# A change to a kernel

A Trainium2 kernel in raw Bass. Each change is traced through the code before it is run; then its result is given, and at the end why.

## The inputs

From the reference program:

~~~python
kernel_name = 'mk_decoder_postln_d1_seqx_r4_9ef18f'
~~~

The reference program's inputs, by name, type and shape:

~~~text
x: float32 [16, 128, 256]
ctx_1024: float32 [16, 128, 256]
L0_attn_wq_lin: float32 [256, 256]
L0_attn_bq_lin: float32 [256]
L0_attn_wk_lin: float32 [256, 256]
L0_attn_bk_lin: float32 [256]
L0_attn_wv_lin: float32 [256, 256]
L0_attn_bv_lin: float32 [256]
L0_attn_wq_loc: float32 [256, 256]
L0_attn_bq_loc: float32 [256]
L0_attn_wk_loc: float32 [256, 256]
L0_attn_bk_loc: float32 [256]
L0_attn_wv_loc: float32 [256, 256]
L0_attn_bv_loc: float32 [256]
L0_attn_wo: float32 [256, 256]
L0_attn_bo: float32 [256]
L0_attn_wg1: float32 [768, 256]
L0_attn_bg1: float32 [256]
L0_attn_wg2: float32 [256, 256]
L0_attn_bg2: float32 [256]
L0_attn_rel_bias: float32 [129, 16]
L0_attn_ln_g: float32 [256]
L0_attn_ln_b: float32 [256]
L0_xattn_Wq: float32 [256, 256]
L0_xattn_Wk: float32 [256, 256]
L0_xattn_Wv: float32 [256, 256]
L0_xattn_Wo: float32 [256, 256]
L0_ffn_router_weight: float32 [32, 256]
L0_ffn_router_bias: float32 [32]
L0_ffn_gate_w: float32 [32, 128, 256]
L0_ffn_up_w: float32 [32, 128, 256]
L0_ffn_down_w: float32 [32, 256, 128]
L0_ffn_shared_gate_w: float32 [256, 256]
L0_ffn_shared_up_w: float32 [256, 256]
L0_ffn_shared_down_w: float32 [256, 256]
~~~

## The kernel

This version passes the check below. Parts that the changes do not touch are left out, as marked.

~~~python
from contextlib import ExitStack
import concourse.bass as bass
import numpy as np
from concourse import mybir
F32 = mybir.dt.float32
F16 = mybir.dt.float16
ALU = mybir.AluOpType
ACT = mybir.ActivationFunctionType
AX_X = mybir.AxisListType.X
U32 = mybir.dt.uint32
P = 128
D = 256
KT = D // P
NB = 16
# ... lines 15 to 20 left out
NE = 32
NGRP = 4
EG = NE // NGRP
TOPK = 4
# ... lines 25 to 30 stand in the diff
BLOCKS = CAP // P
NDEST = NB * P * TOPK
RW = D + 2
# ... lines 34 to 38 left out
TAB_STEPS = 19
# ... lines 40 to 44 left out
C_SG, C_SU, C_SD = 1024, 1280, 1536
# ... lines 46 to 53 left out
W_PIECES = [(0, c * WCHUNK, WCHUNK) for c in (*FIRST_PIECES, *range(NPROJ, W1COLS // WCHUNK))] + [(1, c, 228) for c in range(0, W2COLS, 228)]
# ... lines 55 to 58 left out
def wait(eng, sem, value):
    if not isinstance(value, int) or value > 0:
        eng.wait_ge(sem, value)
def live(n, count=NB):
    return 0 <= n < count
def unrolled(lag, step, count=NB):
# ... lines 65 to 72 stand in the diff
            k = order.index(use) if use in order else 0
            while use in order and i + k // len(order) >= 0:
# ... lines 75 to 81 stand in the diff
    es = ExitStack()
    with es:
        def sb(name, shape, dt=F32, st=es):
            return st.enter_context(nc.sbuf_tensor(name, shape, dt))
        stage_sems = []
        def sem(name):
            stage_sems.append(nc.alloc_semaphore(name=name))
            return stage_sems[-1]
        banks = [es.enter_context(nc.psum_tensor(f"bank{i}", [P, 512], F32)) for i in range(8)]
        xs = sb("xs", [P, NB, D])
# ... lines 92 to 98 left out
        padrow = sb("padrow", [P, RW], U32)
# ... lines 100 to 110 left out
        x_rows = nc.dram_tensor("x_rows", ((NE * BLOCKS + 1) * P, RW), U32, kind="Internal").ap()
# ... lines 112 to 115 left out
        with ExitStack() as st:
# ... lines 117 to 123 left out
            rows = s1("rows", [P, 4 * D])
# ... lines 125 to 179 left out
            LAGS = {"T": 0, "Z2": 8, "P0": 5, "PJ3": 4, "P1": 5, "Z1": 7, "S0": 4, "S1": 4, "P2": 5, "KV0": 5, "KV1": 5, "P3": 5,
                    "TT": 6, "PJ5": 3, "PJ1": 3, "NUM": 5, "WO": 10, "PJ4": 2, "S2": 4, "S3": 4, "PJ2": 3}
            ORDERS = [["PJ3", "S1", "S2"],
# ... lines 183 to 212 left out
            with nc.Block() as block:
                @block.sync
                def _(sp):
                    def piece(c):
                        t, col, width = W_PIECES[c]
# ... lines 218 to 238 left out
                def _(pool):
# ... lines 240 to 248 left out
                    def low_part(c):
                        t, col, width = W_PIECES[c]
# ... lines 251 to 364 left out
                def _(act):
                    def high_part(c):
                        t, col, width = W_PIECES[c]
                        act.wait_ge(w_in[c % WB], 16 * (c // WB + 1))
                        act.activation(w_parts[0][t][:, :, col:col + width], wst[:, c % WB, :, 0:width], ACT.Copy).then_inc(w_hi_done, 1)
                    for c in range(3):
                        t, col, width = W_PIECES[c]
# ... lines 372 to 420 left out
                    def exps(n, g):
                        if live(n):
                            act.wait_ge(sc_part[g], (GH - 1) * (n + 1))
                            act.wait_ge(sc_rd[g], n + 1)
                            for j in range(GH):
                                done = act.activation(sc[:, g, j], sc[:, g, j], ACT.Exp, bias=mn[:, n % 2, g, j:j + 1], scale=-1.0)
# ... lines 427 to 494 left out
                def _(dve):
                    def low_part(c):
                        t, col, width = W_PIECES[c]
# ... lines 498 to 627 left out
                    def x1(n):
# ... lines 629 to 661 left out
                def _(pe):
# ... lines 663 to 665 left out
                    def scores(n, g):
                        if live(n):
# ... lines 668 to 673 left out
                            for m in range(KT):
                                for t, (qq, kk) in enumerate(((q_hi, k_hi), (q_hi, k_lo), (q_lo, k_hi))):
                                    for j in (g, g + 1):
                                        r = slice(32 * j, 32 * j + 32)
                                        done = pe.matmul(sc_bank[j][:, m * 2 * P:(m + 1) * 2 * P], qq[r, s, m],
# ... lines 679 to 759 left out
                    def gate1(n):
                        if live(n):
# ... lines 762 to 766 left out
                            for m in range(KT):
                                t = 0
                                for w, hp in ((w_hi, 0), (w_lo, 0), (w_hi, 1)):
                                    for k in range(6):
                                        part = (lwT_hi, lwT_lo)[hp][:, s, k] if k < 4 else hT[:, n, hp, k - 4]
                                        col = C_WG1 + (k // 2) * D + m * P
# ... lines 773 to 829 left out
        c.sem, c.banks, c.x_rows, c.y_rows = sem, banks, x_rows, y_rows
        c.xs, c.xT, c.w_hi, c.w_lo = xs, hT, w2_hi, w2_lo
        c.ident, c.par, c.neghalf = ident, par, neghalf
        c.tri, c.rbias = sb("tri", [P, P]), sb("rbias", [P, NE])
        c.ones = sb("ones", [P, P])
        c.we_hi, c.we_lo = ([sb(f"{name}{j}", [P, 1 + j // 4, NE * EI], F16) for j in range(5)] for name in ("we_hi", "we_lo"))
        c.first, c.count = sb("first", [P, NE]), sb("count", [P, NE])
# ... lines 837 to 842 stand in the diff
        nc.clear_and_free_semaphores(stage_sems[kept:])
        nc.all_engine_barrier()
        expert_layer(nc, c, consts, out)
class Shared:
    pass
def chain(eng, sem, per, n):
    done = [0]
    def link(instruction):
        done[0] += 1
        instruction.then_inc(sem, 1)
        eng.wait_ge(sem, per * n + done[0])
# ... lines 854 to 857 left out
def cross_attention(nc, c, ctx_t, experts, consts, rbias_d, out):
    sem, banks, xs, w_hi, w_lo, ident, par, neghalf = c.sem, c.banks, c.xs, c.w_hi, c.w_lo, c.ident, c.par, c.neghalf
    ctx_tiles = ctx_t.rearrange("(k p) (b t) -> p k b t", p=P, t=P)
    shared = c
    with ExitStack() as st:
        def s2(name, shape, dt=F32):
            return st.enter_context(nc.sbuf_tensor(name, shape, dt))
# ... lines 865 to 872 stand in the diff
        xk_lo = s2("xk_lo", [P, 2, KT, 2, P], F16)
        xv_hi = s2("xv_hi", [P, 2, NH, HD + 1], F16)
        xv_lo = s2("xv_lo", [P, 2, NH, HD + 1], F16)
# ... lines 876 to 884 left out
        xmv = s2("xmv", [P, 2, 2])
        xvar = s2("xvar", [P, 2, 1])
        xrstd = s2("xrstd", [P, 2, 1])
# ... lines 888 to 907 stand in the diff
            return room[u][:, 0:D].rearrange("p (k t) -> p k t", k=KT)
        def of_heads(u):
            return room[u][:, 0:D].rearrange("p (h d) -> p h d", h=NH)
# ... lines 911 to 914 left out
        rows4 = s2("rows4", [P, RR, TOPK, RW], U32)
# ... lines 916 to 958 left out
        def pair(parts, piece, n):
            return parts[piece][:, :, 2 * n * EI:(2 * n + 2) * EI]
        def arrived(piece):
# ... lines 962 to 967 stand in the diff
                sp.dma_start(shared.tri[:], consts[:, P:2 * P]).then_inc(rc_in, 16)
                sp.dma_start(shared.first[:], consts[:, 2 * P:2 * P + NE]).then_inc(rc_in, 16)
                sp.dma_start(dest_f[:].rearrange("p n k -> p (n k)"), consts[:, 2 * P + 2 * NE + 1:]).then_inc(rc_in, 16)
                sp.dma_start(shared.rbias[:], rbias_d.rearrange("(a n) -> a n", a=1).broadcast_to([P, NE])).then_inc(rc_in, 16)
                def context(n):
                    if live(n):
                        wait(sp, clo_r, n - 1)
                        sp.dma_start(cst[:, n % 2], ctx_tiles[:, :, n]).then_inc(ctx_in[n % 2], 16)
                def expert(n, k):
                    if live(n):
                        wait(sp, we_lo_done[k], len(PIECES[k]) * n)
                        sp.dma_start(east[:, k], experts[:, n, k]).then_inc(we_in[k], 16)
                def spread_rows(n):
                    if live(n):
                        q = n % RR
                        sp.wait_ge(xhl_lo, n + 1)
                        wait(sp, shared.scattered[q], 16 * TOPK * (n // RR))
                        sp.dma_start(rows4[:, q, :, 0:D], xhl[:, n % 4].bitcast(U32).rearrange("p s d -> p (s d)").unsqueeze(1).to_broadcast([P, TOPK, D])
                                     ).then_inc(spread[q], 16)
                for i in range(NB + 7):
                    expert(i - 2, 0)
# ... lines 989 to 994 stand in the diff
                             (grep[:], PAD), (cand[:, :, NE:], PAD), (crep[:], PAD)):
                    pool.memset(t, v).then_inc(ones_set, 1)
                def c_low(n):
                    if live(n):
                        pool.wait_ge(chi_r, n + 1)
                        wait(pool, filled["XPK"], n - 1)
                        wait(pool, filled["XPV"], n - 1)
                        pool.tensor_tensor(c_lo[:, n % 2], cst[:, n % 2], c_hi[:, n % 2], ALU.subtract).then_inc(clo_r, 1)
                def x1_low(n):
                    if live(n):
                        pool.wait_ge(x1hi_r, n + 1)
                        pool.tensor_tensor(x1[:, n % 2, 1], xs[:, n], x1[:, n % 2, 0], ALU.subtract).then_inc(x1lo_r, 1)
# ... lines 1007 to 1012 left out
                def ao_low(n):
                    if live(n):
                        pool.wait_ge(aohi_r, n + 1)
                        pool.tensor_tensor(aox[:, n % 2, 1], ao[:, n % 2], aox[:, n % 2, 0], ALU.subtract).then_inc(aolo_r, 1)
                def pow_(n):
                    if live(n):
# ... lines 1019 to 1021 left out
                        pool.tensor_scalar(xvar[:, s], xmv[:, s, 1:2], LN_EPS, None, ALU.add).then_inc(xln_var, 1)
                        pool.wait_ge(xln_var, n + 1)
                        pool.tensor_tensor(xrstd[:, s], xvar[:, s], neghalf[:], ALU.pow).then_inc(xln_rstd, 1)
                def xhl_low(n):
                    if live(n):
                        pool.wait_ge(xhl_hi, n + 1)
                        pool.tensor_tensor(xhl[:, n % 4, 1], xs[:, n], xhl[:, n % 4, 0], ALU.subtract).then_inc(xhl_lo, 1)
# ... lines 1029 to 1050 left out
            def _(act):
# ... lines 1052 to 1078 left out
                def xq_high(n):
                    if live(n):
                        act.wait_ge(filled["XPQ"], n + 1)
                        wait(act, xsc_ps[NG - 1], n - 1)
                        act.activation(xq_hi[:, n % 2], features("XPQ"), ACT.Copy, scale=-QK_SCALE).then_inc(xqhi_r, 1)
                def xv_high(n):
                    if live(n):
                        act.wait_ge(filled["XPV"], n + 1)
                        wait(act, xpv_ps, NG * (n - 1))
                        act.activation(xv_hi[:, n % 2, :, 0:HD], of_heads("XPV"), ACT.Copy).then_inc(xvhi_r, 1)
                def exps(n, g):
                    if live(n):
                        act.wait_ge(xmn_r[g], n + 1)
                        wait(act, xpT_ps[g], n)
                        for j in range(GH):
                            done = act.activation(scx[:, g, j], sc_bank[g][:, j * P:(j + 1) * P], ACT.Exp, bias=mnx[:, n % 2, g, j:j + 1],
                                                  scale=-1.0)
                        done.then_inc(xsc_exp[g], 1)
                def pT_high(n, g):
                    if live(n):
                        act.wait_ge(xpT_ps[g], n + 1)
                        wait(act, xpv_ps, NG * n + g - 1)
                        act.activation(pTx_hi[:, g % 2], pT_bank[g][:].rearrange("p (h k) -> p h k", h=GH), ACT.Copy).then_inc(xpThi_r[g], 1)
                def ao_high(n):
                    if live(n):
                        act.wait_ge(xpv_rd, n + 1)
                        wait(act, filled["XT2"], n - 1)
                        act.activation(aox[:, n % 2, 0], ao[:, n % 2], ACT.Copy).then_inc(aohi_r, 1)
                def aT_(n):
                    if live(n):
                        act.wait_ge(filled["XT2"], n + 1)
                        wait(act, filled["XWO"], n - 1)
                        act.activation(aT[:, n % 2], flipped("XT2"), ACT.Copy).then_inc(emptied["XT2"], 1)
                def xhl_high(n):
                    if live(n):
# ... lines 1114 to 1116 left out
                        act.activation(xhl[:, n % 4, 0], xs[:, n], ACT.Copy).then_inc(xhl_hi, 1)
                def x2T_(n):
                    if live(n):
                        act.wait_ge(filled["TX"], n + 1)
                        act.activation(shared.xT[:, n], flipped("TX"), ACT.Copy).then_inc(emptied["TX"], 1)
                def logits_exp(n):
                    if live(n):
# ... lines 1124 to 1132 stand in the diff
                    aT_(i - 6)
                    x1_high(i)
                    logits_exp(i - 7)
# ... lines 1136 to 1141 left out
                    pT_high(i - 4, 0)
                    xhl_high(i - 6)
                    pT_high(i - 4, 1)
# ... lines 1145 to 1151 stand in the diff
                dve.wait_ge(ones_set, 7)
                dve.tensor_copy(shared.count[:], shared.first[:]).then_inc(count_set, 1)
                dve.wait_ge(count_set, 1)
# ... lines 1155 to 1159 left out
                def p_low(n, g):
                    if live(n):
                        dve.wait_ge(xpThi_r[g], n + 1)
                        wait(dve, xpv_ps, NG * n + g - 1)
                        dve.tensor_tensor(pTx_lo[:, g % 2], pT_bank[g][:].rearrange("p (h k) -> p h k", h=GH), pTx_hi[:, g % 2],
                                          ALU.subtract).then_inc(xpT_rd[g], 1)
                def xk_low(n):
                    if live(n):
                        wait(dve, xsc_ps[NG - 1], n - 1)
                        dve.wait_ge(xkhi_r, 2 * (n + 1))
                        for b in range(2):
                            dve.scalar_tensor_tensor(xk_lo[:, n % 2, :, b], features("XPK"), par[:, b:b + 1], xk_hi[:, n % 2, :, b],
                                                     ALU.mult, ALU.subtract).then_inc(emptied["XPK"], 1)
                def xq_low(n):
                    if live(n):
                        dve.wait_ge(xqhi_r, n + 1)
                        dve.scalar_tensor_tensor(xq_lo[:, n % 2], features("XPQ"), -QK_SCALE, xq_hi[:, n % 2], ALU.mult, ALU.subtract
                                                 ).then_inc(emptied["XPQ"], 1)
                def xv_low(n):
                    if live(n):
                        dve.wait_ge(xvhi_r, n + 1)
                        dve.tensor_tensor(xv_lo[:, n % 2, :, 0:HD], of_heads("XPV"), xv_hi[:, n % 2, :, 0:HD], ALU.subtract).then_inc(emptied["XPV"], 1)
# ... lines 1182 to 1186 left out
                def ao_(n):
                    if live(n):
                        dve.wait_ge(xpv_rec, n + 1)
                        wait(dve, aolo_r, n - 1)
                        dve.tensor_tensor(ao[:, n % 2].rearrange("p (h d) -> p h d", h=NH), o_heads[:, :, 0:HD],
                                          rsx[:, n % 2].unsqueeze(2).to_broadcast([P, NH, HD]), ALU.mult).then_inc(xpv_rd, 1)
# ... lines 1193 to 1205 left out
                        dve.tensor_scalar(xs[:, n], room["XWO"][:, 0:D], xmv[:, s, 0:1], xrstd[:, s], ALU.subtract, ALU.mult).then_inc(x2_ready, 1)
# ... lines 1207 to 1252 left out
                def places(n):
                    if live(n):
# ... lines 1255 to 1258 left out
                        dve.tensor_tensor(shared.count[:], room["CN"][:, NE:2 * NE], shared.count[:], ALU.add).then_inc(emptied["CN"], 1)
                        link(dve.tensor_tensor(ykey[:, s], slots[:, s], selc[:, s], ALU.mult))
                        dve.wait_ge(emptied["CN"], n + 1)
                def slots_(n):
                    if live(n):
# ... lines 1264 to 1266 left out
                        link(dve.tensor_scalar(slot_ix[:, n], y8[:, s, 0:TOPK], -1.0, None, ALU.add))
                        wait(dve, shared.scattered[z], 16 * TOPK * (n // RR))
                        link(dve.tensor_copy(rows4[:, z, :, D:D + 1], dest_f[:, n].unsqueeze(2)))
                def payload(n):
                    if live(n):
                        s, z = n % 2, n % RR
                        link = chain(dve, pay_step, PAY_STEPS, n)
                        link(dve.tensor_tensor(wpick[:, s], ykey[:, s].unsqueeze(1).to_broadcast([P, TOPK, NE]),
# ... lines 1275 to 1289 stand in the diff
                    slots_(i - 5)
                    mins(i - 1, 2)
                    groups(i - 4)
# ... lines 1293 to 1302 left out
            def _(pe):
# ... lines 1304 to 1306 left out
                W = (w_hi, w_lo)
                C = (c_hi, c_lo)
                def products(u, lhs, rhs, tiles, width, first=True):
                    for m in range(tiles):
                        t = 0
                        for x_, y_ in ((0, 0), (0, 1), (1, 0)):
                            for k in range(KT):
                                last = pe.matmul(room[u][:, m * width:(m + 1) * width], lhs(x_, k, m), rhs(y_, k, m),
                                                 start=first and t == 0, stop=t == 5)
                                t += 1
                    last.then_inc(filled[u], 1)
# ... lines 1318 to 1322 left out
                def x1_T(n):
                    if live(n):
                        wait_turn(pe, "XT", n)
# ... lines 1326 to 1342 left out
                def scores(n, g):
                    if live(n):
# ... lines 1345 to 1349 left out
                        for m in range(KT):
                            for t, (qq, kk) in enumerate(((xq_hi, xk_hi), (xq_hi, xk_lo), (xq_lo, xk_hi))):
                                for j in (g, g + 1):
                                    r = slice(32 * j, 32 * j + 32)
                                    done = pe.matmul(sc_bank[j][:, m * 2 * P:(m + 1) * 2 * P], qq[r, s, m],
# ... lines 1355 to 1376 left out
                def ao_T(n):
                    if live(n):
                        wait_turn(pe, "XT2", n)
                        pe.wait_ge(aolo_r, n + 1)
                        flip("XT2", aox[:, n % 2])
                def out_proj(n):
                    if live(n):
                        wait_turn(pe, "XWO", n)
                        pe.wait_ge(emptied["XT2"], n + 1)
# ... lines 1386 to 1392 left out
                def logits(n):
                    if live(n):
# ... lines 1395 to 1397 left out
                        for x_, y_ in ((0, 0), (0, 1), (1, 0)):
                            for k in range(KT):
                                last = pe.matmul(room["LG"][:, 0:NE], shared.xT[:, n, x_, k], W[y_][:, k, C_RT:C_RT + NE], start=t == 0, stop=t == 5)
                                t += 1
                        last.then_inc(filled["LG"], 1)
                def counts(n):
                    if live(n):
                        wait_turn(pe, "CN", n)
# ... lines 1406 to 1412 stand in the diff
                    ao_T(i - 5)
                    weighted(i - 4, 1)
                    transposed(i - 4, 3)
                    counts(i - 7)
                    logits(i - 6)
                    out_proj(i - 5)
                    scores(i - 3, 2)
                    weighted(i - 4, 2)
# ... lines 1421 to 1437 stand in the diff
    REGS = 16
    L_GT, L_GU, L_SILU, L_HI, L_DN, L_YO = 2, 4, 6, 7, 9, 10
    LAG3 = L_YO
    YS = 4
    with ExitStack() as st:
        def s3(name, shape, dt=F32):
            return st.enter_context(nc.sbuf_tensor(name, shape, dt))
        known = s3("known", [P, 1 + NE])
# ... lines 1446 to 1450 left out
        ntile = s3("ntile", [P, NE])
        cums = s3("cums", [P, 2, PADC + NE])
        after = s3("after", [P, NE])
        taken = s3("taken", [P, NE])
        used = s3("used", [P, 1])
        block = s3("block", [P, 1])
        owner = s3("owner", [P, 1])
# ... lines 1458 to 1473 stand in the diff
            eh_hi = s3t("eh_hi", [P, U, EI], F16)
            eh_lo = s3t("eh_lo", [P, U, EI], F16)
        yg = s3("yg", [P, YS, TOPK * D])
        ypair = s3("ypair", [P, 2, 2 * D])
        yquad = s3("yquad", [P, 2, D])
        ysum = s3("ysum", [P, 4, D])
        fin = s3("fin", [P, 4, D])
        fstats = s3("fstats", [P, 2, 6])
        fmv = s3("fmv", [P, 4, 2])
        fvar = s3("fvar", [P, 2, 1])
# ... lines 1484 to 1493 stand in the diff
        dn_ps, yo_r = sem("dn_ps"), sem("yo_r")
        stored = [sem(f"stored{k}") for k in range(YO)]
        y_in = [sem(f"y_in{k}") for k in range(YS)]
# ... lines 1497 to 1504 stand in the diff
            return xg[:, q, D + w:D + w + 1].bitcast(dt)
        with nc.Block() as block_:
# ... lines 1507 to 1523 stand in the diff
                        sp.wait_ge(tab_ready, 2)
                    if n >= NE and n % REGS == 0:
                        _, rows = nc.values_load_multi_w_load_instructions(
                            tile_row[0:1, n - NE:n - NE + REGS], engines=[mybir.EngineType.SP], min_val=0, max_val=NE * CAP,
                            skip_runtime_bounds_check_because="the table's rows are at most NE * CAP")
                    if n >= G:
                        m = n - G
                        sp.wait_ge(stored[m % YO], 16 * (m // YO + 1))
                    sp.dma_start(xg[:, n % G], c.x_rows[bass.ds(rows[n % REGS] if n >= NE else rows[n], P), :]).then_inc(gathered[n % G], 16)
                for q in range(YO):
                    sp.wait_ge(stored[q], 16 * NT // YO)
                for n in range(NB):
                    wait(sp, pair_r, n - YS + 1)
                    sp.dma_start(yg[:, n % YS], c.y_rows[n * P * TOPK:(n + 1) * P * TOPK, :].rearrange("(p k) d -> p (k d)", k=TOPK)
                                 ).then_inc(y_in[n % YS], 16)
                for p in range(4):
                    sp.wait_ge(sent[p], 16 * NB // 4)
            @block_.gpsimd
            def _(pool):
# ... lines 1543 to 1547 left out
                def final(i, p, h):
                    n = i
                    if live(n):
                        pool.wait_ge(y_in[n % YS], 16 * (n // YS + 1))
                        wait(pool, quad_r, n - 1)
                        pool.tensor_tensor(ypair[:, n % 2], yg[:, n % YS, 0:2 * D], yg[:, n % YS, 2 * D:4 * D], ALU.add).then_inc(pair_r, 1)
                    n = i - 2
                    if live(n):
                        pool.wait_ge(f_var, n + 1)
                        wait(pool, fin_r, n - 1)
                        pool.tensor_tensor(frstd[:, n % 2], fvar[:, n % 2], neghalf[:], ALU.pow).then_inc(f_rstd, 1)
# ... lines 1559 to 1574 stand in the diff
                        act.wait_ge(gt_ps, n + 1)
                        wait(act, gu_ps, n - U + 1)
                        act.activation(gT[:, n % U], GT_BANK[n % len(GT_BANK)], ACT.Copy).then_inc(gt_r, 1)
                    n = i - L_HI
                    if live(n, NT):
                        act.wait_ge(eh_r, n + 1)
                        wait(act, dn_ps, n - U + 1)
                        act.activation(eh_hi[:, n % U], eh[:, n % U], ACT.Copy).then_inc(ehhi_r, 1)
                    n = i - L_SILU
                    if live(n, NT):
                        act.wait_ge(gu_ps, n + 1)
                        wait(act, eh_r, n - U + 1)
                        act.activation(eg[:, n % U], GU_BANK[n % len(GU_BANK)][:, 0:EI], ACT.Silu).then_inc(eg_r, 1)
                unrolled(LAG3, tile, NT)
                for n in range(NB):
                    act.wait_ge(fin_r, n + 1)
# ... lines 1591 to 1597 stand in the diff
                dve.wait_ge(pads, 1)
                link(dve.tensor_scalar(thr[:], known[:, 2:1 + NB], float(P), None, ALU.mult))
                link(dve.tensor_tensor(over[:], cnt[:].unsqueeze(2).to_broadcast([P, NE, NB - 1]),
                                       thr[:].unsqueeze(1).to_broadcast([P, NE, NB - 1]), ALU.is_gt))
                link(dve.tensor_reduce(ntile[:], over[:], AX_X, ALU.add))
# ... lines 1603 to 1611 left out
                link(dve.scalar_tensor_tensor(taken[:], after[:], 1.0, ntile[:], ALU.mult, ALU.mult, accum_out=used[:]))
                link(dve.scalar_tensor_tensor(block[:], owner[:], float(BLOCKS), place, ALU.mult, ALU.add))
                link(dve.tensor_tensor(block[:], block[:], used[:], ALU.subtract))
                link(dve.tensor_scalar(block[:], block[:], 1.0, float(NE * BLOCKS), ALU.add, ALU.min))
                link(dve.tensor_scalar(owner[:], owner[:], float(NE - 1), None, ALU.min))
                link(dve.tensor_scalar(diag[:, 0], ident[:], owner[:], None, ALU.mult))
                link(dve.tensor_scalar(diag[:, 1], ident[:], block[:], None, ALU.mult))
# ... lines 1619 to 1642 stand in the diff
                        dve.wait_ge(dn_ps, n + 1)
                        wait(dve, stored[n % YO], 16 * (n // YO))
                        dve.tensor_scalar(yo[:, n % YO], DN_BANK[n % 2][:, 0:D], xg_word(F32, n % G, 1), None, ALU.mult).then_inc(yo_r, 1)
                    n = i - L_HI
                    if live(n, NT):
                        dve.wait_ge(ehhi_r, n + 1)
                        wait(dve, dn_ps, n - U + 1)
                        dve.tensor_tensor(eh_lo[:, n % U], eh[:, n % U], eh_hi[:, n % U], ALU.subtract).then_inc(ehlo_r, 1)
                    n = i - L_SILU
                    if live(n, NT):
                        dve.wait_ge(eg_r, n + 1)
                        wait(dve, ehlo_r, n - U + 1)
                        dve.tensor_tensor(eh[:, n % U], GU_BANK[n % len(GU_BANK)][:, EI:2 * EI], eg[:, n % U], ALU.mult).then_inc(eh_r, 1)
                unrolled(LAG3, tile, NT)
                def final(i, p, h):
                    n = i
                    if live(n):
                        dve.wait_ge(pair_r, n + 1)
                        wait(dve, ysum_r, n - 1)
                        dve.tensor_tensor(yquad[:, n % 2], ypair[:, n % 2, 0:D], ypair[:, n % 2, D:2 * D], ALU.add).then_inc(quad_r, 1)
                        dve.wait_ge(quad_r, n + 1)
                        wait(dve, fin_r, n - 3)
                        dve.tensor_tensor(ysum[:, n % 4], yquad[:, n % 2], xs[:, n], ALU.add).then_inc(ysum_r, 1)
# ... lines 1666 to 1672 left out
                        dve.tensor_scalar(fvar[:, p], fmv[:, n % 4, 1:2], LN_EPS, None, ALU.add).then_inc(f_var, 1)
# ... lines 1674 to 1681 left out
            def _(pe):
                def products(o, lhs, rhs, tiles, width):
                    for m in range(tiles):
                        t = 0
                        for x_, y_ in ((0, 0), (0, 1), (1, 0)):
                            for k in range(KT):
                                done = pe.matmul(o[:, m * width:(m + 1) * width], lhs(x_, k, m), rhs(y_, k, m),
# ... lines 1689 to 1715 stand in the diff
                            pe.wait_ge(tab_ready, 2)
                        if n >= NE and n % REGS == 0:
                            _, values = nc.values_load_multi_w_load_instructions(
                                tile_e[0:1, n - NE:n - NE + REGS], engines=[mybir.EngineType.PE], min_val=0, max_val=(NE - 1) * EI,
                                skip_runtime_bounds_check_because="the table's values are at most (NE - 1) * EI")
                            owners.extend(values)
                        e = owners[n]
                        pe.wait_ge(gt_r, n + 1)
                        wait(pe, eh_r, n - len(GU_BANK) + 1)
                        products(GU_BANK[n % len(GU_BANK)], lambda s_, k, m: E[s_][m * KT + k][:, 0, bass.ds(e, EI)], lambda s_, k, m: gT[:, n % U, s_, k], 2, P).then_inc(gu_ps, 1)
                    n = i
                    if live(n, NT):
                        pe.wait_ge(gathered[n % G], 16 * (n // G + 1))
                        wait(pe, gt_r, n - len(GT_BANK) + 1)
                        for part in range(2):
                            for k in range(KT):
                                done = pe.transpose(GT_BANK[n % len(GT_BANK)][:, part, k], xg[:].bitcast(F16)[:, n % G, (part * KT + k) * P:(part * KT + k + 1) * P],
                                                    c.ident16[:])
                        done.then_inc(gt_ps, 1)
                    n = i - L_DN
                    if live(n, NT):
                        e = owners[n]
# ... lines 1738 to 1743 stand in the diff
                        done.then_inc(dn_ps, 1)
                unrolled(LAG3, tile, NT)
def kernel(**inp):
# ... lines 1747 to 1772 left out
    eye, earlier = np.eye(P, dtype=np.float32), (place[:, None] < place[None]).astype(np.float32)
# ... lines 1774 to 1784 left out
~~~

## The check

Each version is built for the chip and then run in the instruction-level simulator with its race detector on. The run must end, and the outputs must be finite and agree with the reference within bounds. A version can fail by a data race, a semaphore race, a deadlock, NaN or inf, wrong values, a read of memory that it has not written, or a refusal by the build. The simulator fills memory that was never written with NaN and refuses most reads of bytes that still belong to an earlier tile. The race detector takes semaphore waits and drains, with what follows from them, as order. Queue order serves between TensorE's matmuls and transposes, except in the row-tile case below; on another engine it does not order a compute instruction's write after an earlier compute instruction's read, whatever the distance. It also counts as data races, when nothing orders them, two engines on one PSUM bank and 32-partition quadrant, reads included; two matmuls from different row tiles of one tiling mode into one bank and quadrant; and two Pool instructions in which different Q7 cores both read or both write the same 16 partitions, the cores being counted from each operand's start partition. A wait on an engine's compute instruction covers its earlier compute instructions. Most reads of SBUF or PSUM bytes last written under another tensor's name are refused, padding included.

## Change 1, to the kernel above

~~~diff
--- before.py
+++ after.py
@@ -25,6 +25,8 @@
 EI = 128
 EW = 6 * EI
 PIECES = ((0, 1, 2), (3, 4))
+NCH = NB // 2
+FIRST_SH = 17
 ROUTE_SCALE = 2.5
 NT = NB * TOPK + NE
 CAP = NB * P + P
@@ -65,8 +67,8 @@
     for i in range(count + lag):
         step(i, i % 2, i // 2)
 class Turns:
-    def __init__(self, orders, lags, reads, emptied):
-        self.orders, self.lags, self.reads, self.emptied = orders, lags, reads, emptied
+    def __init__(self, orders, lags, reads, emptied, counts={}):
+        self.orders, self.lags, self.reads, self.emptied, self.counts = orders, lags, reads, emptied, counts
     def wait(self, pe, use, n):
         i = n + self.lags[use]
         for order in self.orders:
@@ -75,7 +77,7 @@
                 k -= 1
                 prev = order[k % len(order)]
                 tile = i + k // len(order) - self.lags[prev]
-                if 0 <= tile < NB:
+                if 0 <= tile < self.counts.get(prev, NB):
                     pe.wait_ge(self.emptied[prev], self.reads.get(prev, 1) * (tile + 1))
                     break
 def decoder_kernel(nc, x, ctx_t, wcat, vecs, rowvecs, rel_bias, consts, masks, experts, rbias_d, out):
@@ -837,6 +839,7 @@
         c.ident16 = sb("ident16", [P, P], F16)
         c.padrow, c.padded = padrow, padded
         c.scattered = [sem(f"scattered{k}") for k in range(RR)]
+        c.fill_row, c.fill_r, c.filled = sb("fill_row", [P, NE], U32), sem("fill_r"), sem("filled")
         kept = len(stage_sems)
         cross_attention(nc, c, ctx_t, experts, consts, rbias_d, out)
         nc.all_engine_barrier()
@@ -865,8 +868,12 @@
         cst = s2("cst", [P, 2, KT, P])
         c_hi = s2("c_hi", [P, 2, KT, P], F16)
         c_lo = s2("c_lo", [P, 2, KT, P], F16)
-        x1 = s2("x1", [P, 2, 2, D], F16)
-        x1T = s2("x1T", [P, 2, 2, KT, P], F16)
+        with ExitStack() as to_queries:
+            x1 = to_queries.enter_context(nc.sbuf_tensor("x1", [P, 2, 2, D], F16))
+            x1T = to_queries.enter_context(nc.sbuf_tensor("x1T", [P, 2, 2, KT, P], F16))
+        shid = s2("shid", [P, 2, KT, P])
+        sh_hi = s2("sh_hi", [P, 2, KT, P], F16)
+        sh_lo = s2("sh_lo", [P, 2, KT, P], F16)
         xq_hi = s2("xq_hi", [P, 2, KT, P], F16)
         xq_lo = s2("xq_lo", [P, 2, KT, P], F16)
         xk_hi = s2("xk_hi", [P, 2, KT, 2, P], F16)
@@ -888,20 +895,23 @@
         o_bank, shared_banks = banks[4], banks[0:4] + banks[5:8]
         o_heads = o_bank[:, 0:NH * (HD + 1)].rearrange("p (h d) -> p h d", h=NH)
         LAGS = {"TX": 6, "XPV": 3, "S0": 3, "S1": 3, "XT2": 5, "P3": 4, "CN": 7, "LG": 6, "XWO": 5, "S2": 3, "S3": 3, "P1": 3,
-                "XT": 0, "P0": 3, "XPK": 2, "P2": 3, "XPQ": 1}
+                "XT": 0, "P0": 3, "XPK": 2, "P2": 3, "XPQ": 1, "GU0": FIRST_SH, "GU1": FIRST_SH, "SD": FIRST_SH + 1}
         ORDERS = [["TX", "CN", "P0"],
                   ["S2", "P2"],
                   ["XPV", "LG", "S3"],
                   ["P3", "P1"],
-                  ["S1", "XT"],
-                  ["XT2", "XWO", "XPQ"],
-                  ["S0", "XPK"]]
+                  ["S1", "XT", "GU0"],
+                  ["XT2", "XWO", "XPQ", "GU1"],
+                  ["S0", "XPK", "SD"]]
         room = {u: shared_banks[[u in order for order in ORDERS].index(True)] for u in LAGS}
         sc_bank, pT_bank = [room[f"S{g}"] for g in range(NG)], [room[f"P{g}"] for g in range(NG)]
         x2_ready = sem("x2_ready")
         filled = {u: sem(f"xps_{u}") for u in LAGS}
         emptied = {u: x2_ready if u == "XWO" else sem(f"xrd_{u}") for u in LAGS}
-        wait_turn = Turns(ORDERS, LAGS, {"XPK": 2}, emptied).wait
+        wait_turn = Turns(ORDERS, LAGS, {"XPK": 2, "GU0": 2, "GU1": 2}, emptied, {"GU0": NCH, "GU1": NCH, "SD": NCH}).wait
+        shhi_r, shlo_r = sem("shhi_r"), sem("shlo_r")
+        def gate_up(b, j):
+            return room[f"GU{b}"][:, j * D:(j + 1) * D].rearrange("p (k t) -> p k t", k=KT)
         def flipped(u):
             return room[u][:].bitcast(F16)[:, 0:2 * D].rearrange("p (s k t) -> p s k t", s=2, k=KT)
         def features(u):
@@ -962,6 +972,13 @@
             k = int(piece >= len(PIECES[0]))
             at = 2 * EI * (piece - k * len(PIECES[0]))
             return east[:, k, at:at + 2 * EI * (1 + piece // 4)].rearrange("p (h w) -> p h w", w=2 * EI)
+        def pad_rows(eng, kind, part):
+            eng.wait_ge(shared.fill_r, 1)
+            _, rows = nc.values_load_multi_w_load_instructions(
+                shared.fill_row[0:1, part * NE // 2:(part + 1) * NE // 2], engines=[kind], min_val=0, max_val=NE * CAP - P,
+                skip_runtime_bounds_check_because="an expert's rows start at a multiple of CAP and are at most CAP - P")
+            for v in rows:
+                eng.dma_start(shared.x_rows[bass.ds(v, P), :], shared.padrow[:]).then_inc(shared.filled, 16)
         with nc.Block() as block:
             @block.sync
             def _(sp):
@@ -989,6 +1006,7 @@
                     spread_rows(i - 7)
                     expert(i - 4, 1)
                     context(i)
+                pad_rows(sp, mybir.EngineType.SP, 0)
             @block.gpsimd
             def _(pool):
                 for t, v in ((xv_hi[:, :, :, HD:HD + 1], 1.0), (xv_lo[:, :, :, HD:HD + 1], 0.0), (shared.ones[:], 1.0), (gsum[:, :, NGRP:], PAD),
@@ -1124,9 +1142,21 @@
                         act.wait_ge(filled["LG"], n + 1)
                         wait(act, score_step, SCORE_STEPS * (n - 2) + 1)
                         act.activation(rt_e[:, n % 2], room["LG"][:, 0:NE], ACT.Exp, scale=-1.0).then_inc(emptied["LG"], 1)
-                for i in range(NB + 7):
+                def sh_gate(n, b):
+                    if live(n, NCH):
+                        act.wait_ge(filled[f"GU{b}"], n + 1)
+                        wait(act, shlo_r, n)
+                        act.activation(shid[:, b], gate_up(b, 0), ACT.Silu).then_inc(emptied[f"GU{b}"], 1)
+                def sh_high(n):
+                    if live(n, NCH):
+                        act.wait_ge(emptied["GU0"], 2 * (n + 1))
+                        act.wait_ge(emptied["GU1"], 2 * (n + 1))
+                        wait(act, filled["SD"], n)
+                        act.activation(sh_hi[:], shid[:], ACT.Copy).then_inc(shhi_r, 1)
+                for i in range(NB + 11):
                     ao_high(i - 6)
                     pT_high(i - 5, 2)
+                    sh_high(i - FIRST_SH - 2)
                     xv_high(i - 4)
                     we_high(i - 4, 0)
                     x2T_(i - 7)
@@ -1145,7 +1175,10 @@
                     xk_high(i - 3)
                     exps(i - 4, 3)
                     x1T_(i - 1)
+                    sh_gate(i - FIRST_SH - 1, 0)
                     xq_high(i - 2)
+                    sh_gate(i - FIRST_SH - 1, 1)
+                pad_rows(act, mybir.EngineType.Activation, 1)
             @block.vector
             def _(dve):
                 dve.wait_ge(rc_in, 64)
@@ -1275,15 +1308,35 @@
                                                y8[:, s, 0:TOPK].unsqueeze(2).to_broadcast([P, TOPK, NE]), ALU.is_equal))
                         link(dve.tensor_tensor(wpick[:, s], wpick[:, s], wt[:, s].unsqueeze(1).to_broadcast([P, TOPK, NE]), ALU.mult))
                         link(dve.tensor_reduce(rows4[:, z].bitcast(F32)[:, :, D + 1], wpick[:, s], AX_X, ALU.add))
-                for i in range(NB + 5):
+                def sh_mult(n, b):
+                    if live(n, NCH):
+                        dve.wait_ge(emptied[f"GU{b}"], 2 * n + 1)
+                        dve.tensor_tensor(shid[:, b], gate_up(b, 1), shid[:, b], ALU.mult).then_inc(emptied[f"GU{b}"], 1)
+                def sh_low(n):
+                    if live(n, NCH):
+                        dve.wait_ge(shhi_r, n + 1)
+                        wait(dve, filled["SD"], n)
+                        dve.tensor_tensor(sh_lo[:], shid[:], sh_hi[:], ALU.subtract).then_inc(shlo_r, 1)
+                def sh_add(n):
+                    if live(n, NCH):
+                        dve.wait_ge(filled["SD"], n + 1)
+                        dve.tensor_tensor(xs[:, 2 * n:2 * n + 2], room["SD"][:].rearrange("p (b d) -> p b d", b=2), xs[:, 2 * n:2 * n + 2], ALU.add
+                                          ).then_inc(emptied["SD"], 1)
+                for i in range(NB + 9):
                     chosen(i - 5)
+                    sh_mult(i - FIRST_SH + 1, 0)
                     xq_low(i)
                     p_low(i - 2, 2)
+                    sh_mult(i - FIRST_SH + 1, 1)
                     xv_low(i - 1)
+                    sh_add(i - FIRST_SH)
                     mins(i - 1, 1)
                     weights(i - 5)
                     places(i - 5)
+                    if i == NB + 4:
+                        dve.tensor_scalar(shared.fill_row[:], shared.count[:], -1.0, None, ALU.add).then_inc(shared.fill_r, 1)
                     mins(i - 1, 0)
+                    sh_low(i - FIRST_SH + 1)
                     scores_(i - 4)
                     st(i - 3)
                     p_low(i - 2, 3)
@@ -1406,7 +1459,25 @@
                         pe.wait_ge(mask_step, MASK_STEPS * (n + 1))
                         pe.matmul(room["CN"][:, 0:NE], shared.tri[:], selc[:, n % 2], start=True, stop=True)
                         pe.matmul(room["CN"][:, NE:2 * NE], shared.ones[:], selc[:, n % 2], start=True, stop=True).then_inc(filled["CN"], 1)
-                for i in range(NB + 7):
+                def sh_in(n, b):
+                    if live(n, NCH):
+                        wait_turn(pe, f"GU{b}", n)
+                        for j, col in enumerate((C_SG, C_SU)):
+                            for m in range(KT):
+                                t = 0
+                                for x_, y_ in ((0, 0), (1, 0), (0, 1)):
+                                    for k in range(KT):
+                                        done = pe.matmul(gate_up(b, j)[:, m], W[x_][:, k, col + m * P:col + (m + 1) * P], shared.xT[:, 2 * n + b, y_, k],
+                                                         start=t == 0, stop=t == 5)
+                                        t += 1
+                        done.then_inc(filled[f"GU{b}"], 1)
+                def sh_out(n):
+                    if live(n, NCH):
+                        H = (sh_hi, sh_lo)
+                        wait_turn(pe, "SD", n)
+                        pe.wait_ge(shlo_r, n + 1)
+                        products("SD", lambda s, k, m: H[s][:, m, k], lambda s, k, m: W[s][:, k, C_SD:C_SD + D], 2, D)
+                for i in range(NB + 10):
                     x2_T(i - 6)
                     v_proj(i - 3)
                     scores(i - 3, 0)
@@ -1421,17 +1492,17 @@
                     weighted(i - 4, 3)
                     transposed(i - 3, 1)
                     x1_T(i)
+                    sh_in(i - FIRST_SH, 0)
                     transposed(i - 3, 0)
                     k_proj(i - 2)
+                    sh_out(i - FIRST_SH - 1)
                     transposed(i - 3, 2)
                     q_proj(i - 1)
+                    sh_in(i - FIRST_SH, 1)
                     weighted(i - 3, 0)
 def expert_layer(nc, c, consts, out):
     sem, banks, xs, W, ident, neghalf = c.sem, c.banks, c.xs, (c.w_hi, c.w_lo), c.ident, c.neghalf
     E = (c.we_hi, c.we_lo)
-    CT = 2
-    NCH = NB // CT
-    CW = CT * P
     U = 6
     G = 20
     YO = 8
@@ -1458,16 +1529,11 @@
         diag = s3("diag", [P, 2, P])
         tile_e = s3("tile_e", [P, P], U32)
         tile_row = s3("tile_row", [P, P], U32)
-        fill_row = s3("fill_row", [P, NE], U32)
         with ExitStack() as before_tail:
             def s3t(name, shape, dt=F32):
                 return before_tail.enter_context(nc.sbuf_tensor(name, shape, dt))
             xg = s3t("xg", [P, G, RW], U32)
             yo = s3t("yo", [P, YO, D])
-            sgate = s3t("sgate", [P, 2, KT, CW])
-            shid = s3t("shid", [P, 2, KT, CW])
-            sh_hi = s3t("sh_hi", [P, 2, KT, CW], F16)
-            sh_lo = s3t("sh_lo", [P, 2, KT, CW], F16)
             gT = s3t("gT", [P, U, 2, KT, P], F16)
             eg = s3t("eg", [P, U, EI])
             eh = s3t("eh", [P, U, EI])
@@ -1484,10 +1550,7 @@
         frstd = s3("frstd", [P, 2, 1])
         k_in = sem("k_in")
         pads = sem("pads")
-        fill_r, filled = sem("fill_r"), sem("filled")
         tab_step, tab_ps, tab_ready = sem("tab_step"), sem("tab_ps"), sem("tab_ready")
-        sg_ps, su_ps, sd_ps = sem("sg_ps"), sem("su_ps"), sem("sd_ps")
-        sg_r, shid_r, shhi_r, shlo_r, sacc_r = sem("sg_r"), sem("shid_r"), sem("shhi_r"), sem("shlo_r"), sem("sacc_r")
         gathered = [sem(f"gathered{k}") for k in range(G)]
         gt_ps, gt_r = sem("gt_ps"), sem("gt_r")
         gu_ps, eg_r, eh_r, ehhi_r, ehlo_r = sem("gu_ps"), sem("eg_r"), sem("eh_r"), sem("ehhi_r"), sem("ehlo_r")
@@ -1497,8 +1560,7 @@
         pair_r, quad_r, ysum_r = sem("pair_r"), sem("quad_r"), sem("ysum_r")
         f_stat, f_mv, f_var, f_rstd, fin_r = sem("f_stat"), sem("f_mv"), sem("f_var"), sem("f_rstd"), sem("fin_r")
         sent = [sem(f"sent{k}") for k in range(4)]
-        G_BANK, U_BANK, D_BANK = banks[0:2], banks[2:4], banks[4:6]
-        TAB_BANK = banks[5]
+        TAB_BANK = banks[4]
         GT_BANK = [b[:].bitcast(F16)[:, 0:2 * D].rearrange("p (s k t) -> p s k t", s=2, k=KT) for b in banks[5:8]]
         GU_BANK, DN_BANK = banks[0:3], banks[3:5]
         def xg_word(dt, q, w):
@@ -1507,17 +1569,10 @@
             @block_.sync
             def _(sp):
                 sp.dma_start(known[:], consts[:, 2 * P + NE:2 * P + 2 * NE + 1]).then_inc(k_in, 16)
-                sp.wait_ge(fill_r, 1)
-                for half_ in range(2):
-                    _, rows = nc.values_load_multi_w_load_instructions(
-                        fill_row[0:1, half_ * NE // 2:(half_ + 1) * NE // 2], engines=[mybir.EngineType.SP], min_val=0, max_val=NE * CAP - P,
-                        skip_runtime_bounds_check_because="an expert's rows start at a multiple of CAP and are at most CAP - P")
-                    for v in rows:
-                        sp.dma_start(c.x_rows[bass.ds(v, P), :], c.padrow[:]).then_inc(filled, 16)
                 for q in range(RR):
                     sp.wait_ge(c.scattered[q], 16 * TOPK * len(range(q, NB, RR)))
                 sp.wait_ge(c.padded, 16)
-                sp.wait_ge(filled, 16 * NE)
+                sp.wait_ge(c.filled, 16 * NE)
                 rows = [e * CAP for e in range(NE)]
                 for n in range(NT):
                     if n == NE:
@@ -1559,16 +1614,6 @@
                 unrolled(2, final)
             @block_.scalar
             def _(act):
-                def shared_chunk(i, p, h):
-                    n = i
-                    if live(n, NCH):
-                        act.wait_ge(sg_ps, n + 1)
-                        wait(act, shid_r, n - 1)
-                        act.activation(sgate[:, p], G_BANK[p][:].rearrange("p (m t) -> p m t", m=KT), ACT.Silu).then_inc(sg_r, 1)
-                        act.wait_ge(shid_r, n + 1)
-                        wait(act, sd_ps, n - 1)
-                        act.activation(sh_hi[:, p], shid[:, p], ACT.Copy).then_inc(shhi_r, 1)
-                unrolled(0, shared_chunk, NCH)
                 def tile(i, s, h):
                     n = i - L_GT
                     if live(n, NT):
@@ -1591,7 +1636,6 @@
                     act.dma_start(out[n], fin[:, n % 4]).then_inc(sent[n % 4], 16)
             @block_.vector
             def _(dve):
-                dve.tensor_scalar(fill_row[:], c.count[:], -1.0, None, ALU.add).then_inc(fill_r, 1)
                 link = chain(dve, tab_step, TAB_STEPS, 0)
                 link(dve.tensor_tensor(cnt[:], c.count[:], c.first[:], ALU.subtract))
                 dve.wait_ge(k_in, 16)
@@ -1619,24 +1663,6 @@
                 dve.wait_ge(tab_ps, 1)
                 dve.tensor_scalar(tile_row[:], TAB_BANK[:, P:2 * P], float(P), None, ALU.mult).then_inc(tab_ready, 1)
                 dve.tensor_scalar(tile_e[:], TAB_BANK[:, 0:P], float(EI), None, ALU.mult).then_inc(tab_ready, 1)
-                def shared_chunk(i, p, h):
-                    n = i
-                    if live(n, NCH):
-                        dve.wait_ge(sg_r, n + 1)
-                        dve.wait_ge(su_ps, n + 1)
-                        wait(dve, shlo_r, n - 1)
-                        dve.tensor_tensor(shid[:, p], U_BANK[p][:].rearrange("p (m t) -> p m t", m=KT), sgate[:, p], ALU.mult
-                                          ).then_inc(shid_r, 1)
-                        dve.wait_ge(shhi_r, n + 1)
-                        wait(dve, sd_ps, n - 1)
-                        dve.tensor_tensor(sh_lo[:, p], shid[:, p], sh_hi[:, p], ALU.subtract).then_inc(shlo_r, 1)
-                    n, q = i - 1, 1 - p
-                    if live(n, NCH):
-                        dve.wait_ge(sd_ps, n + 1)
-                        some = slice(n * CT, n * CT + CT)
-                        dve.tensor_tensor(xs[:, some], D_BANK[q][:].rearrange("p (a d) -> p a d", a=CT), xs[:, some], ALU.add
-                                          ).then_inc(sacc_r, 1)
-                unrolled(1, shared_chunk, NCH)
                 def tile(i, s, h):
                     n = i - L_YO
                     if live(n, NT):
@@ -1689,27 +1715,11 @@
                                                  start=t == 0, stop=t == 5)
                                 t += 1
                     return done
-                def shared_chunk(i, p, h):
-                    n = i
-                    if live(n, NCH):
-                        for col, bank, done in ((C_SG, G_BANK[p], sg_ps), (C_SU, U_BANK[p], su_ps)):
-                            wait(pe, shid_r, n - 1)
-                            products(bank, lambda s, k, m: W[s][:, k, col + m * P:col + (m + 1) * P],
-                                     lambda s, k, m: c.xT[:, n * CT:(n + 1) * CT, s, k], KT, CW).then_inc(done, 1)
-                    n, q = i - 1, 1 - p
-                    if live(n, NCH):
-                        H = (sh_hi, sh_lo)
-                        pe.wait_ge(shlo_r, n + 1)
-                        wait(pe, sacc_r, n - 1)
-                        products(D_BANK[q], lambda s, k, m: H[s][:, q, k, m * P:(m + 1) * P],
-                                 lambda s, k, m: W[s][:, k, C_SD:C_SD + D], CT, D).then_inc(sd_ps, 1)
-                    if i == 0:
+                owners = [e * EI for e in range(NE)]
+                def tile(i, s, h):
+                    if i == L_GU + 1:
                         pe.wait_ge(tab_step, TAB_STEPS)
                         pe.matmul(TAB_BANK[:, 0:2 * P], c.ones[:], diag[:].rearrange("p s t -> p (s t)"), start=True, stop=True).then_inc(tab_ps, 1)
-                unrolled(1, shared_chunk, NCH)
-                pe.wait_ge(sacc_r, NCH)
-                owners = [e * EI for e in range(NE)]
-                def tile(i, s, h):
                     n = i - L_GU
                     if live(n, NT):
                         if n == NE:
@@ -1738,6 +1748,8 @@
                         H = (eh_hi, eh_lo)
                         pe.wait_ge(ehlo_r, n + 1)
                         wait(pe, yo_r, n - 1)
+                        if n == 1:
+                            pe.wait_ge(tab_ready, 2)
                         for t, (x_, y_) in enumerate(((0, 0), (0, 1), (1, 0))):
                             done = pe.matmul(DN_BANK[n % 2][:, 0:D].rearrange("p (h w) -> p h w", h=2), H[x_][:, n % U], E[y_][4][:, :, bass.ds(e, EI)],
                                              start=t == 0, stop=t == 2)
~~~

### Trace

1. Diff in order.
- Constants `NCH`=8 and `FIRST_SH`=17. `Turns` gains `counts`.
- `c.fill_row` and sems `fill_r`, `filled` come before `kept`.
- `x1`, `x1T` are entered in a stack closed at once; `shid`, `sh_hi`, `sh_lo` follow.
- Uses `GU0`, `GU1`, `SD` join the banks of S1/XT, XT2/XWO/XPQ and S0/XPK.
- `pad_rows` runs on SP and ACT.
- ACT, DVE and PE loops lengthen to NB+11, NB+9, NB+10 with the `sh_*` steps.
- In `expert_layer` the shared chunk, its buffers and sems go. `TAB_BANK` becomes `banks[4]`. The table matmul moves into `tile` at i=5. DN n=1 waits `tab_ready`.

2. Trip counts. PE: `sh_in(i - 17)` gives n=0 at 17 and n=7 at 24; `sh_out(i - 18)` ends at 25, the last trip. ACT: `sh_gate(i - 18)` ends at 25, `sh_high(i - 19)` at 26, the last trip. DVE: `sh_mult(i-16)` and `sh_low(i-16)` end at 23, `sh_add(i-17)` at 24, the last. Nothing is dropped.

3. Do the new SBUF names overlay live bytes? x1 is 2·2·256·2 = 2048 B and x1T is 2048 B; shid is 2048 B, sh_hi and sh_lo 1024 B each. A stack allocator puts them exactly on x1 and x1T. Last PE reads: `x1_T(15)` at i=15, `q_proj(15)` at i=16. The first shid write is `sh_gate(0,0)`, after `filled["GU0"]` from PE i=17. Pool's `x1_low(15)` precedes `x1lo_r`, on which the transpose depends. sh_hi is written after `emptied["GU0"]`, sh_lo after `shhi_r`. Each new name is written before it is read: `sh_high` reads both halves of shid after both counters reach 2(n+1). Ordered.

4. Can reuse of shid, sh_hi or sh_lo race? `sh_gate(n)` has `wait(act, shlo_r, n)`, so sh_low(n-1), and through `shhi_r` sh_high(n-1), have read shid. `sh_high` and `sh_low` both wait `filled["SD"]` >= n, so sh_out(n-1) has read its operands. `sh_mult` waits 2n+1; ACT's and DVE's increments alternate, and the next ACT increment follows the DVE one through shlo_r, so no other increment can satisfy that wait.

5. Turns on the S1 bank. GU0 n=0 at i=17: XT tile 17 is dead, S1 tile 14 gives a wait for 15. S1 tile 15 at i=18 finds GU0 tile 0, waits 2. GU0 n=1 waits S1 >= 16. n=2 at i=19 skips XT and S1 and waits GU0 >= 4. GU1: XT2 at i=18 waits GU1 >= 2; GU1 n=1 waits x2_ready >= 14; n=4 at i=21 waits GU1 >= 8. SD n=0 at i=18 waits S0 >= 16, n=1 waits SD >= 1. The PE loop issues scores, x1_T, sh_in 0, k_proj, sh_out, q_proj, sh_in 1, as the ORDERS lists say. Bank handover is covered, ACT's and DVE's reads of one GU bank included, as DVE waits for ACT's increment.

6. Does the handover deadlock? `scores(15,0)` on PE 18 needs sh_mult(0,0), DVE 16, which needs sh_gate(0,0) at the end of ACT 18. The printed steps of ACT 18 are fed by PE 17: exps(14,3), xk_high(15), pT_high(14,0). `ao_T(13)` on PE 18 needs sh_mult(0,1), behind p_low(14,2), which needs pT_high(14,2), second in ACT 19 and fed by PE 17. sh_high(0) follows third in ACT 19. sh_low(0) in DVE 16 stands behind xv_low(15), mins(15,1), places(11) and mins(15,0), fed by PE 18 up to counts(11); p_low(14,3) comes after it and feeds weighted(14,3), before sh_out(0). No cycle.

7. A second cycle to test: sh_mult(2,0) on DVE 18 needs the end of ACT 20, whose xhl_high(14) needs x2 of tile 14. In steady state xq_low(i) stands at the same DVE place and waits xq_high at the same ACT place, so x2 of i-4 must precede DVE i's xq_low, and the only earlier printed step is `chosen`. sh_gate b=0 stands just before xq_high, so it asks for nothing new. The unprinted steps of those loops cannot be checked here.

8. Is xT ready? `sh_in(n,b)` reads tile 2n+b at i=17+n, after logits(11+n) in that trip, which reads the same tiles; 2n+1 <= 11+n for all n<=7. The wait on `emptied["TX"]` in logits is in lines left out.

9. `sh_add` rewrites xs tiles 2n, 2n+1 in place while ACT and Pool read them for xhl. It waits `filled["SD"]`, a PE instruction behind logits of those tiles, hence behind x2_T, which depends on xhl. Closed transitively. One PSUM input, one SBUF input: legal by the Trainium skill's PSUM page.

10. Arithmetic. gate_up(b,j)[:,m] is 128 features by 128 tokens; each six-matmul group ends before the next `start`, so the whole-bank bit clear that the PSUM page describes cannot hurt one. sh_out takes `H[s][:, m, k]` with m as token tile; output is 2·256 = 512 fp32, one bank. xs tile 2n+m matches.

11. pad_rows. DVE at i=20 has just run places(15), whose `dve.wait_ge(emptied["CN"], n + 1)` closes the count update before `fill_row` reads it. Both queues wait `fill_r` >= 1. Halves are 0:16 and 16:32; 32 DMAs make 512 = `16 * NE`, the only waited value, so the two queues cannot satisfy it early. Rows lie just past each expert's own rows, within CAP = 2176 >= 2048+128, disjoint from scattered rows and other experts. Both sems stand before `kept` and are not cleared. padrow was filled in the earlier block.

12. The table's bank. At i=5 PE waits `tab_step` >= 19, then writes banks[4]. No printed step before that needs DVE's tile loop: GU n=3, first to wait eh_r, is at i=7. DVE needs only tab_ps. DN n=0 at i=9 uses banks[3]; n=1 uses banks[4] and waits `tab_ready` >= 2, after both DVE reads. GT and GU banks 5-7 and 0-2 do not meet bank 4.

13. Removed waits. `pe.wait_ge(sacc_r, NCH)` guarded banks of the removed chunk; the `all_engine_barrier` now stands between. xs sums are done before that barrier, and `final` reads them later. Persistent SBUF grows by 128 B. The semaphore total in stage 2 rises by about ten; the full count stands in lines left out.

14. Weighing: no certain fault. The riskiest access is `sh_gate(0,0)` writing shid on x1's bytes and handing bank S1 on mid-drain; `act.wait_ge(filled[f"GU{b}"], n + 1)` and S1's wait for GU0 >= 2 close it. The remaining doubt is a cycle or semaphore limit in unprinted lines. A pass is forecast.

Verdict before the run: it passes the check (chance of passing: 82 in 100).

### Result

The version passed the check. It also gave the right result on a Trainium2 chip.

## Why change 1 passed

A near version failed with a data race:

~~~text
PsumBankConflict: PSUM bank conflict (core 0): DVE READ(bank5) and the earlier PE WRITE(bank5) both use PSUM bank 5, partitions 0-31, and nothing orders them: the earlier instruction is PE instruction #6037 and engine DVE is only synchronized with PE instructions through #6033.
Prior Instruction I-18599 :  PE Matmult out=[dt.float16@bank5_set+384:[[1024, 128], [1, 128]]] in=[dt.float16@ident16_set:[[128, 128], [1, 128]], dt.float16@xg_set+384:[[10320, 128], [1, 128]]] start_tensor_calc=True stop_tensor_calc=True is_transpose=True tile_size=(128, 128) tile_position=(0, 0)  update:S[gt_ps]++1
[cut]
~~~

From that version to this one:

~~~diff
--- before.py
+++ after.py
@@ -1561,5 +1561,5 @@
         f_stat, f_mv, f_var, f_rstd, fin_r = sem("f_stat"), sem("f_mv"), sem("f_var"), sem("f_rstd"), sem("fin_r")
         sent = [sem(f"sent{k}") for k in range(4)]
-        TAB_BANK = banks[5]
+        TAB_BANK = banks[4]
         GT_BANK = [b[:].bitcast(F16)[:, 0:2 * D].rearrange("p (s k t) -> p s k t", s=2, k=KT) for b in banks[5:8]]
         GU_BANK, DN_BANK = banks[0:3], banks[3:5]
@@ -1716,8 +1716,9 @@
                                 t += 1
                     return done
-                pe.wait_ge(tab_step, TAB_STEPS)
-                pe.matmul(TAB_BANK[:, 0:2 * P], c.ones[:], diag[:].rearrange("p s t -> p (s t)"), start=True, stop=True).then_inc(tab_ps, 1)
                 owners = [e * EI for e in range(NE)]
                 def tile(i, s, h):
+                    if i == L_GU + 1:
+                        pe.wait_ge(tab_step, TAB_STEPS)
+                        pe.matmul(TAB_BANK[:, 0:2 * P], c.ones[:], diag[:].rearrange("p s t -> p (s t)"), start=True, stop=True).then_inc(tab_ps, 1)
                     n = i - L_GU
                     if live(n, NT):
@@ -1748,4 +1749,6 @@
                         pe.wait_ge(ehlo_r, n + 1)
                         wait(pe, yo_r, n - 1)
+                        if n == 1:
+                            pe.wait_ge(tab_ready, 2)
                         for t, (x_, y_) in enumerate(((0, 0), (0, 1), (1, 0))):
                             done = pe.matmul(DN_BANK[n % 2][:, 0:D].rearrange("p (h w) -> p h w", h=2), H[x_][:, n % U], E[y_][4][:, :, bass.ds(e, EI)],
~~~

The easiest place to break is the table's bank. DVE reads `TAB_BANK` twice, into `tile_row` and `tile_e`, while PE goes on to the expert tiles.

In the near version `TAB_BANK = banks[5]`, which is also `GT_BANK[0]`, and the table matmul stood before the tile loop. The first tile's four transposes wait for `gathered`; the `gt_r` wait is for n-2 and does not apply to the first tiles. Nothing made them wait for DVE's reads. The message fits: the write to bank5 at +384 from `xg` at +384 is the fourth transpose of a tile in slot 0, likely tile 0, and PE #6037 is four past #6033, likely the table matmul. The DVE read is likely `tile_row` or `tile_e`; the message does not name it.

Now the table uses `banks[4]`, which is `DN_BANK[1]`. Its first other writer is DN n=1 at i=10, behind `pe.wait_ge(tab_ready, 2)`, and both reads raise `tab_ready`. PE reaches the matmul at i=5 without needing DVE's tile loop: GU's `eh_r` wait begins at n=3, i=7.

The rule, from the task's check and the message, is that two engines on one bank and quadrant must be ordered, reads included. The Trainium skill's PSUM page gives the same for the chip. The near version on a chip: not run.

The trace in hindsight. The forecast was right. Step 12 decided it: bank 4 is apart from banks 0-2 and 5-7, and `tab_ready` >= 2 stands before DN n=1.

Step 8 is false in "logits(11+n) in that trip, which reads the same tiles": at i=17 logits reads tile 11 and `sh_in` tiles 0 and 1. What holds is that logits of tile 2n+1 is in trip 2n+7, never later than 17+n for n <= 7.

Step 14 called `sh_gate(0,0)` the riskiest access; the near failure was at the table's bank, which step 12 had closed.

Steps 6, 7, 8, 9 and 11 rested partly on left-out lines: other loop steps, `emptied["TX"]`, the body of `x2_T` and the filling of `padrow`. The pass settles the doubts over a cycle and the semaphore count for this build and run.

To carry over. When a one-off PSUM result is moved to another bank or next to a pipelined loop, find the first later PE write to that bank and check that it waits for the other engine's last read; check also that the new wait sits after everything that reader needs.
